# A change to a kernel

A Trainium2 kernel in raw Bass. Each change is traced through the code before it is run; then its result is given, and at the end why.

## The inputs

From the reference program:

~~~python
kernel_name = 'mk_adj_preln_d1_adj_r2_e0acf6'
_drawn_inputs = setup_inputs
def setup_inputs(seed: int=0):
    np.random.seed(seed)
    _w = jnp.asarray
    def _rec_inputs():
        import jax
        import jax.numpy as jnp
        _gk = jax.random.key(seed)
        x = -0.0002928 + 1 * jax.random.normal(jax.random.fold_in(_gk, 1), (8, 1024, 256), jnp.float32)
        _w = (1.0 + jnp.arange(1024, dtype=jnp.float32)) ** (-0.5)
        _w = _w / _w.mean()
        _pij = jnp.clip(0.0078125 * _w[:, None] * _w[None, :], 0.0, 1.0)
        _a = jax.random.uniform(jax.random.fold_in(_gk, 2), (1024, 1024)) < _pij
        _af = _a.astype(jnp.float32)
        adj = _af
        return (x, adj)
    x, adj = _rec_inputs()
    def _L0_gnn_setup():
        import jax, jax.numpy as jnp
        import numpy as np
        B, N, D, H = (4, 1024, 256, 8)
        HD = D // H
        key = jax.random.key(seed)
        ks = jax.random.split(key, 10)
        x = jax.random.normal(ks[0], (B, N, D), dtype=jnp.float32)
        adj = (jax.random.uniform(ks[1], (N, N)) < 0.1).astype(jnp.float32)
        s = 1.0 / np.sqrt(D)
        Wq = jax.random.normal(ks[2], (D, D), dtype=jnp.float32) * s
        Wk = jax.random.normal(ks[3], (D, D), dtype=jnp.float32) * s
        Wv = jax.random.normal(ks[4], (D, D), dtype=jnp.float32) * s
        Wo = jax.random.normal(ks[5], (D, D), dtype=jnp.float32) * s
        bq = jnp.zeros((D,), jnp.float32)
        bk = jnp.zeros((D,), jnp.float32)
        bv = jnp.zeros((D,), jnp.float32)
        bo = jnp.zeros((D,), jnp.float32)
        return {'x': x, 'adj': adj, 'Wq': Wq, 'bq': bq, 'Wk': Wk, 'bk': bk, 'Wv': Wv, 'bv': bv, 'Wo': Wo, 'bo': bo}
    _L0_gnn_all = _L0_gnn_setup()
    _L0_gnn_in = {k: v for k, v in _L0_gnn_all.items() if k in ('Wq', 'bq', 'Wk', 'bk', 'Wv', 'bv', 'Wo', 'bo')}
    del _L0_gnn_all
    return {'x': x, 'adj': adj, 'L0_gnn_Wq': _L0_gnn_in['Wq'], 'L0_gnn_bq': _L0_gnn_in['bq'], 'L0_gnn_Wk': _L0_gnn_in['Wk'], 'L0_gnn_bk': _L0_gnn_in['bk'], 'L0_gnn_Wv': _L0_gnn_in['Wv'], 'L0_gnn_bv': _L0_gnn_in['bv'], 'L0_gnn_Wo': _L0_gnn_in['Wo'], 'L0_gnn_bo': _L0_gnn_in['bo']}
def setup_inputs(seed=0):
    import zlib
    import numpy as np
    out = dict(_drawn_inputs(seed))
    spreads = {'L0_gnn_bq': (0.0, 0.701),
     'L0_gnn_bk': (0.0, 0.8),
     'L0_gnn_bv': (0.0, 0.1),
     'L0_gnn_bo': (0.0, 0.1)}
    factors = {}
    for name, (base, spread) in spreads.items():
        noise = np.random.default_rng([zlib.crc32(name.encode()), seed]).standard_normal(out[name].shape)
        drawn = base * np.exp(spread * noise) if base else spread * noise
        out[name] = jnp.asarray(drawn.astype(out[name].dtype))
    for name, factor in factors.items():
        out[name] = (out[name] * factor).astype(out[name].dtype)
    return out
~~~

## The kernel

This version passes the check below. Parts that the changes do not touch are left out, as marked.

~~~python
from contextlib import ExitStack
import concourse.bass as bass
from concourse import mybir
F32 = mybir.dt.float32
F32R = mybir.dt.float32r
ALU = mybir.AluOpType
ACT = mybir.ActivationFunctionType
P = 128
BANK = 512
BATCH, TOKENS, DIM, HEADS = 8, 1024, 256, 8
HEAD_DIM = DIM // HEADS
PARTS = P // HEAD_DIM
PHASES = HEADS // PARTS
TILES = TOKENS // P
DCH = DIM // P
CHUNKS = TOKENS // BANK
UNIT_TILES = 2
UNIT_Q = UNIT_TILES * P
UNIT_ROWS = UNIT_TILES * PARTS
UNITS = TILES // UNIT_TILES
ROWS = UNITS * UNIT_ROWS
BATCH_ROWS = PHASES * ROWS
BATCH_UNITS = PHASES * UNITS
RING = 4
EPS = 1e-5
MASKED = 1e9
START_MIN = 3.0e38
QK_STEPS = 2 * CHUNKS
# ... lines 29 to 43 stand in the diff
    out_v = out.rearrange("b (t p) d -> b p t d", p=P)
    adj_v = adj.rearrange("(t p) k -> p t k", p=P)
    with ExitStack() as ctx:
        def sb(name, shape, dt=F32):
            return ctx.enter_context(nc.sbuf_tensor(name, shape, dt))
        def pb(name, shape, dt=F32):
            return ctx.enter_context(nc.psum_tensor(name, shape, dt))
        def sem(name):
            return ctx.enter_context(nc.semaphore(name))
        mask = sb("mask", [P, TILES, TOKENS])
        q_stack = [sb(f"q_stack{g}", [P, PARTS, TOKENS], F32R) for g in range(PHASES)]
        k_stack = [sb(f"k_stack{g}", [P, PARTS, TOKENS], F32R) for g in range(PHASES)]
        rows = sb("rows", [P, RING, TOKENS])
        turned_p = sb("turned_p", [P, PARTS, TILES, UNIT_Q])
        hi = [sb(f"{n}_hi", [P, TOKENS], F32R) for n in "qk"]
        lo = [sb(f"{n}_lo", [P, TOKENS], F32R) for n in "qk"]
        ht = sb("ht", [P, DCH, TOKENS])
        xn = sb("xn", [P, TILES, DIM])
        v = [sb(f"v{g}", [P, TILES, P]) for g in range(PHASES)]
# ... lines 63 to 65 left out
        inv_wide = sb("inv_wide", [P, UNIT_TILES, PARTS, HEAD_DIM])
        inv_t = sb("inv_t", [P, UNIT_Q])
        ident = sb("ident", [P, P])
        bv_row = sb("bv_row", [P, DIM])
        bo_row = sb("bo_row", [P, DIM])
        bias = {n: sb(f"b{n}_col", [P, PHASES]) for n in "qk"}
        row_min = sb("row_min", [P, RING])
        row_sum = sb("row_sum", [P, 2, UNIT_ROWS])
        row_inv = sb("row_inv", [P, UNIT_ROWS])
        stats = sb("stats", [P, TILES, 6])
        mean_var = sb("mean_var", [P, TILES, 2])
        ln = {n: sb(f"ln_{n}", [P, TILES]) for n in ("neg_mean", "var", "power", "rstd", "t0", "t1", "t2")}
        ps_scores = [pb(f"ps_scores{i}", [P, TOKENS]) for i in range(2)]
        ps_turn = [pb(f"ps_turn{i}", [P, PARTS, P]) for i in range(2)]
        ps_heads = pb("ps_heads", [P, BANK])
        ps_side = pb("ps_side", [P, BANK])
        START = 1
        weights_in = sem("weights_in")
# ... lines 84 to 90 stand in the diff
        ident_ready = sem("ident_ready")
        stats_done = sem("stats_done")
        moments_done = sem("moments_done")
        ln_chain = sem("ln_chain")
        normed = sem("normed")
        scores_done = sem("scores_done")
        masked = sem("masked")
        exp_done = sem("exp_done")
        turn_a = sem("turn_a")
        turn_b = sem("turn_b")
        copied_a = sem("copied_a")
        copied_b = sem("copied_b")
        heads_done = sem("heads_done")
        inv_done = sem("inv_done")
        inv_spread = sem("inv_spread")
        inv_turned = sem("inv_turned")
        inv_copied = sem("inv_copied")
        heads_normed = sem("heads_normed")
        ht_turned = sem("ht_turned")
        ht_done = sem("ht_done")
        qk_done = sem("qk_done")
        hi_done = sem("hi_done")
        lo_done = sem("lo_done")
        v_done = sem("v_done")
        v_ready = sem("v_ready")
        o_done = sem("o_done")
        res_ready = sem("res_ready")
        out_ready = sem("out_ready")
        def row(b, g, i):
            return b * BATCH_ROWS + (g * ROWS + i)
        def unit(b, g, u):
            return b * BATCH_UNITS + (g * UNITS + u)
        def ahead(g, i, k):
            return g * ROWS + i + k
        def qk_step(b, g, s):
# ... lines 126 to 152 stand in the diff
            def load_x(b):
                sp.dma_start(xn[:], x_v[b]).then_inc(x_in, 16)
            def load_res(b, u):
                sp.dma_start(res[:, u % 2], x_v[b, :, u * UNIT_TILES:(u + 1) * UNIT_TILES, :]
                             ).then_inc(res_in[u % 2], 16)
# ... lines 158 to 171 stand in the diff
            for n, src in zip("qk", (bq, bk)):
                sp.dma_start(bias[n][:], src.rearrange("(g p) -> p g", p=P), allow_slow_non_contiguous=True).then_inc(weights_in, 16)
            for row_t, src in ((bv_row, bv), (bo_row, bo)):
                sp.dma_start(row_t[:], src.partition_broadcast(P)).then_inc(weights_in, 16)
            sp.dma_start(mask[:], adj_v).then_inc(mask_in, 16)
# ... lines 177 to 197 stand in the diff
            pool.sem_inc(inv_spread, START)
            pool.memset(ident[:], 0.0).then_inc(turn_b, RING)
            pool.wait_ge(turn_b, RING)
            pool.affine_select(out=ident[:], in_=ident[:], compare_op=ALU.not_equal, fill=1.0, base=0,
                               pattern=[[-1, P]], channel_multiplier=1).then_inc(ident_ready, 1)
            pool.memset(ln["power"][:], -0.5).then_inc(ln_chain, 1)
            pool.wait_ge(weights_in, 8 * 16)
            LN_STEPS = 7
            def own():
                pool.wait_ge(ident_ready, 1)
            def norm(b):
                base = b * LN_STEPS + 1
                count = held(pool, b * TILES + TILES)
                own()
                pool.wait_ge(moments_done, count)
                mean, var = mean_var[:, :, 0], mean_var[:, :, 1]
                pool.tensor_scalar(ln["neg_mean"][:], mean, -1.0, None, ALU.mult).then_inc(ln_chain, 1)
                pool.tensor_scalar(ln["var"][:], var, EPS, None, ALU.add).then_inc(ln_chain, 1)
# ... lines 216 to 221 left out
                count = held(pool, base + 5)
                own()
                pool.wait_ge(ln_chain, count)
# ... lines 225 to 227 left out
                count = held(pool, base + 7)
                own()
                pool.wait_ge(ln_chain, count)
                for t in range(TILES):
                    pool.tensor_scalar(xn[:, t, :], xn[:, t, :], ln["neg_mean"][:, t:t + 1],
                                       ln["rstd"][:, t:t + 1], ALU.add, ALU.mult).then_inc(normed, 1)
            norm(0)
            def body(b, last):
                for g in range(PHASES):
                    for u in range(UNITS):
                        count = held(pool, unit(b, g, u) + 1)
                        own()
                        pool.wait_ge(inv_done, count)
                        pool.wait_ge(inv_turned, count)
                        pool.tensor_copy(inv_wide[:], row_inv[:].rearrange("p (t h) -> p t h", h=PARTS)
                                         .unsqueeze(3).to_broadcast([P, UNIT_TILES, PARTS, HEAD_DIM])
                                         ).then_inc(inv_spread, 1)
                        if g == 0 and u == 1 and not last:
                            norm(b + 1)
                        if g == 0 and u == 3 or g == 1 and u < UNITS - 1:
                            k = 0 if g == 0 else u + 1
                            pool.wait_ge(res_in[k % 2], (b * (UNITS // 2) + (k // 2 + 1)) * 16)
# ... lines 250 to 256 stand in the diff
                act.wait_ge(masked, n + 1)
                u, j = m // UNIT_ROWS, m % UNIT_ROWS
                nc.scalar.activation(rows[:, m % RING, :], rows[:, m % RING, :], ACT.Exp,
                                     bias=row_min[:, m % RING:m % RING + 1], scale=-1.0,
                                     accum_out=row_sum[:, u % 2, j:j + 1]).then_inc(exp_done, 1)
            def copy_a(b, g, i):
                act.wait_ge(turn_a, row(b, g, i) + 1)
                t, h = i // PARTS % UNIT_TILES, i % PARTS
                nc.scalar.activation(turned_p[:, h, 0:PARTS, t * P:(t + 1) * P], ps_turn[0][:], ACT.Copy
                                     ).then_inc(copied_a, 1)
            def high_part(b, g, s):
                act.wait_ge(qk_done, qk_step(b, g, s) + 1)
                nc.scalar.activation(hi[s % 2][:, s // 2 * BANK:(s // 2 + 1) * BANK], ps_side[:], ACT.Identity,
                                     bias=bias["qk"[s % 2]][:, g:g + 1]).then_inc(hi_done, 1)
            def copy_ht(b, s):
# ... lines 272 to 280 stand in the diff
            for s in range(HT_STEPS):
                copy_ht(0, s)
# ... lines 283 to 305 stand in the diff
                count = held(dve, n + 1)
                dve.wait_ge(mask_ready, 1)
                dve.wait_ge(scores_done, count)
                dve.wait_ge(turn_b, count)
                nc.vector.tensor_tensor_reduce(out=rows[:, m % RING, :], in0=ps_scores[m % 2][:],
                                               in1=mask[:, qt, :], scale=1.0, scalar=START_MIN,
                                               op0=ALU.add, op1=ALU.min,
                                               accum_out=row_min[:, m % RING:m % RING + 1]).then_inc(masked, 1)
            def tile_of(m):
                return m % ROWS // PARTS
            def copy_b(b, g, i):
                dve.wait_ge(turn_b, row(b, g, i) + (RING + 1))
                t, h = i // PARTS % UNIT_TILES, i % PARTS
                nc.vector.tensor_copy(turned_p[:, h, PARTS:TILES, t * P:(t + 1) * P], ps_turn[1][:]
                                      ).then_inc(copied_b, 1)
            def low_part(b, g, s):
                dve.wait_ge(hi_done, qk_step(b, g, s) + 1)
                cols = slice(s // 2 * BANK, (s // 2 + 1) * BANK)
                nc.vector.scalar_tensor_tensor(out=lo[s % 2][:, cols], in0=ps_side[:],
                                               scalar=bias["qk"[s % 2]][:, g:g + 1],
                                               in1=hi[s % 2][:, cols].bitcast(F32),
                                               op0=ALU.add, op1=ALU.subtract).then_inc(lo_done, 1)
            def copy_v(b, g, s):
                dve.wait_ge(v_done, v_step(b, g, s) + 1)
                nc.vector.tensor_tensor(v[g][:, s * PARTS:(s + 1) * PARTS, :],
                                        ps_side[:].rearrange("p (t n) -> p t n", n=P),
                                        bv_row[:, g * P:(g + 1) * P].unsqueeze(1).to_broadcast([P, PARTS, P]),
                                        ALU.add).then_inc(v_ready, 1)
            def moments(b, t):
                if t == 0:
                    dve.wait_ge(x_in, (b + 1) * 16)
                nc.vector.bn_stats(stats[:, t, :], xn[:, t, :]).then_inc(stats_done, 1)
                count = held(dve, b * TILES + (t + 1))
# ... lines 339 to 357 stand in the diff
            dve.sem_inc(heads_normed, START)
            for t in range(TILES):
                moments(0, t)
            dve.wait_ge(weights_in, 8 * 16)
            nc.vector.tensor_scalar(w["q"][:], w["q"][:], -SCALE, None, ALU.mult).then_inc(weights_ready, 1)
            nc.vector.tensor_scalar(bias["q"][:], bias["q"][:], -SCALE, None, ALU.mult).then_inc(weights_ready, 1)
            dve.wait_ge(weights_ready, 2)
            for s in range(QK_STEPS):
                low_part(0, 0, s)
            dve.wait_ge(mask_in, 16)
            nc.vector.tensor_scalar(mask[:], mask[:], 1.0, -MASKED, ALU.subtract, ALU.mult).then_inc(mask_ready, 1)
            dve.wait_ge(mask_ready, 1)
            for s in range(V_STEPS):
# ... lines 371 to 424 stand in the diff
                    mm = nc.tensor.matmul(ps_scores[m % 2][:, c * BANK:(c + 1) * BANK],
# ... lines 426 to 441 stand in the diff
                                      ht[:, k, s // 2 * BANK:(s // 2 + 1) * BANK],
                                      start=(k == 0), stop=(k == DCH - 1))
                if k == DCH - 1:
                    mm.then_inc(qk_done, 1)
            def values(g, s, half):
                for t in range(half * 2, half * 2 + 2):
                    tok = slice((s * PARTS + t) * P, (s * PARTS + t + 1) * P)
                    for k in range(DCH):
                        mm = nc.tensor.matmul(ps_side[:, t * P:(t + 1) * P], ht[:, k, tok],
                                              w["v"][:, k, g * P:(g + 1) * P], start=(k == 0), stop=(k == DCH - 1))
                if half == 1:
                    mm.then_inc(v_done, 1)
            def turn_ht(s):
                c, k = s // DCH, s % DCH
                for t in range(PARTS):
# ... lines 457 to 463 stand in the diff
                for g in range(PHASES):
                    mm = nc.tensor.matmul(ps_side[:, t * DIM:(t + 1) * DIM], lhs[g], w["o"][:, g, :],
# ... lines 466 to 483 stand in the diff
            for s in range(HT_STEPS):
                if s:
                    pe.wait_ge(ht_done, s)
                turn_ht(s)
            pe.wait_ge(weights_ready, 2)
            pe.wait_ge(ht_done, HT_STEPS)
            for s in range(QK_STEPS):
                if s:
                    pe.wait_ge(lo_done, s)
                for k in range(DCH):
                    qk(0, 0, s, k)
            pe.wait_ge(lo_done, QK_STEPS)
            for s in range(V_STEPS):
                if s:
# ... lines 498 to 556 stand in the diff
    import numpy as _np
    import concourse.bacc as _bacc
    from concourse.bass_utils import run_bass_kernel_spmd as _run
    nc = _bacc.Bacc("TRN2", target_bir_lowering=False, num_devices=1)
    arrays, args = {}, []
    for name in _INS:
        a = _np.ascontiguousarray(inputs[name])
        arrays[f"in_{name}"] = a
        args.append(nc.dram_tensor(f"in_{name}", a.shape, mybir.dt.from_np(a.dtype), kind="ExternalInput").ap())
    args.append(nc.dram_tensor("out_0", (BATCH, TOKENS, DIM), F32, kind="ExternalOutput").ap())
    gnn_kernel(nc, *args)
    r = _run(nc, [arrays], core_ids=[0])
    return r.results[0]["out_0"]
~~~

## The check

Each version is built for the chip and then run in the instruction-level simulator with its race detector on. The run must end, and the outputs must be finite and agree with the reference within bounds. A version can fail by a data race, a semaphore race, a deadlock, NaN or inf, wrong values, a read of memory that it has not written, or a refusal by the build. The simulator fills memory that was never written with NaN and refuses most reads of bytes that still belong to an earlier tile.

## Change 1, to the kernel above

~~~diff
--- before.py
+++ after.py
@@ -29,15 +29,30 @@
 V_STEPS = TILES * P // BANK
 HT_STEPS = DCH * CHUNKS
 PREP_STEPS = HT_STEPS + QK_STEPS + V_STEPS
-BATCH_STEPS = HT_STEPS + 2 * (QK_STEPS + V_STEPS) + BATCH_UNITS + UNITS
-STACK_DMAS = 2 * PARTS * PARTS
-QK_SLOTS = {0: (0, 0), 1: (0, 1), 2: (1, 0), 3: (1, 1), 4: (2, 0), 5: (2, 1), 8: (3, 0), 9: (3, 1)}
-V_SLOTS = ({10: (0, 0), 11: (0, 1), 12: (1, 0), 13: (1, 1)},
-           {12: (0, 0), 13: (0, 1), 16: (1, 0), 17: (1, 1)})
-HT_SLOTS = {24: 0, 25: 1, 26: 2, 27: 3}
-O_SLOTS = {10: (0, 0), 11: (0, 1), 18: (1, 0), 19: (1, 1), 26: (2, 0), 27: (2, 1)}
-NORM_ROW = 1
-STATS_SLOT = 10
+HEAD_DMAS = 2 * PARTS
+SIDE = ({1: ("inv", 0, 0, 1), 2: ("qk", 0, 0, 2), 3: ("qk", 0, 1, 2), 4: ("o", 3, 0, 2), 5: ("o", 3, 1, 2),
+         6: ("qk", 1, 0, 2), 7: ("qk", 1, 1, 2), 9: ("inv", 0, 0, 1), 10: ("qk", 2, 0, 2), 11: ("qk", 2, 1, 2),
+         12: ("qk", 3, 0, 2), 13: ("qk", 3, 1, 2), 14: ("v", 0, 0, 2), 15: ("v", 0, 1, 2), 17: ("inv", 0, 0, 1),
+         18: ("v", 1, 0, 2), 19: ("v", 1, 1, 2), 20: ("ht", 0, 0, 1), 21: ("ht", 1, 0, 1), 22: ("ht", 2, 0, 1),
+         23: ("ht", 3, 0, 1), 25: ("inv", 0, 0, 1)},
+        {1: ("inv", 0, 0, 1), 2: ("qk", 0, 0, 2), 3: ("qk", 0, 1, 2), 4: ("qk", 1, 0, 2), 5: ("qk", 1, 1, 2),
+         6: ("qk", 2, 0, 2), 7: ("qk", 2, 1, 2), 9: ("inv", 0, 0, 1), 10: ("qk", 3, 0, 2), 11: ("qk", 3, 1, 2),
+         12: ("o", 0, 0, 2), 13: ("o", 0, 1, 2), 14: ("v", 0, 0, 2), 15: ("v", 0, 1, 2), 17: ("inv", 0, 0, 1),
+         18: ("v", 1, 0, 2), 19: ("v", 1, 1, 2), 20: ("o", 1, 0, 2), 21: ("o", 1, 1, 2), 25: ("inv", 0, 0, 1),
+         28: ("o", 2, 0, 2), 29: ("o", 2, 1, 2)})
+HEAD = 6
+NORM_ROW = 3
+STATS_SLOT = 8
+def side_work(g, i, first, last):
+    work = SIDE[g].get(i)
+    if work is None:
+        return None
+    kind = work[0]
+    if first and g == 0 and i < HEAD and kind in ("inv", "o"):
+        return None
+    if last and (kind == "ht" or g == 1 and kind in ("qk", "v")):
+        return None
+    return work
 def gnn_kernel(nc, x, adj, Wq, bq, Wk, bk, Wv, bv, Wo, bo, out):
     SCALE = float(HEAD_DIM) ** -0.5
     x_v = x.rearrange("b (t p) d -> b p t d", p=P)
@@ -84,7 +99,7 @@
         mask_in = sem("mask_in")
         x_in = sem("x_in")
         res_in = [sem(f"res_in{i}") for i in range(2)]
-        stacked = [sem(f"stacked{g}") for g in range(PHASES)]
+        stacked = [[sem(f"stacked{g}_{h}") for h in range(PARTS)] for g in range(PHASES)]
         out_stored = sem("out_stored")
         weights_ready = sem("weights_ready")
         mask_ready = sem("mask_ready")
@@ -126,27 +141,21 @@
             return b * (2 * QK_STEPS) + (g * QK_STEPS + s)
         def v_step(b, g, s):
             return b * (2 * V_STEPS) + (g * V_STEPS + s)
-        order = []
-        for g in range(PHASES):
-            for i in range(ROWS):
-                if i in QK_SLOTS and QK_SLOTS[i][1] == 0:
-                    order.append(("qk", g, QK_SLOTS[i][0]))
-                if i in V_SLOTS[g] and V_SLOTS[g][i][1] == 0:
-                    order.append(("v", g, V_SLOTS[g][i][0]))
-                if g == 0 and i in HT_SLOTS:
-                    order.append(("ht", g, HT_SLOTS[i]))
-                if g == 1 and i in O_SLOTS and O_SLOTS[i][1] == 0:
-                    order.append(("o", g, O_SLOTS[i][0]))
-                if i % UNIT_ROWS == UNIT_ROWS - 1:
-                    order.append(("inv", g, i // UNIT_ROWS))
-        order.append(("o", 1, UNITS - 1))
-        assert len(order) == BATCH_STEPS
         def held(eng, count):
             return count if isinstance(count, int) else eng.snap(eng.to_reg(count))
-        def batches(eng, body):
+        def slots(eng, slot, tail):
+            def rest_of(b, last):
+                for g in range(PHASES):
+                    for i in range(HEAD if g == 0 else 0, ROWS):
+                        slot(b, g, i, False, last)
+            for i in range(HEAD):
+                slot(0, 0, i, True, False)
             with eng.Fori(0, BATCH - 1) as b:
-                body(b, False)
-            body(BATCH - 1, True)
+                rest_of(b, False)
+                for i in range(HEAD):
+                    slot(b + 1, 0, i, False, False)
+            rest_of(BATCH - 1, True)
+            tail()
         block = ctx.enter_context(nc.Block())
         @block.sync
         def _(sp):
@@ -158,14 +167,14 @@
             def stack(bg, g, rows_before):
                 if rows_before is not None:
                     sp.wait_ge(scores_done, rows_before)
-                for t, dst, parts in ((0, q_stack[g], (hi[0], lo[0], hi[0], lo[0])),
-                                      (1, k_stack[g], (hi[1], hi[1], lo[1], lo[1]))):
-                    sp.wait_ge(lo_done, qk_step(bg, g, QK_STEPS - 2 + t) + 1)
-                    for r in range(PARTS):
-                        for h in range(PARTS):
+                sp.wait_ge(lo_done, qk_step(bg, g, QK_STEPS - 1) + 1)
+                for h in range(PARTS):
+                    for dst, parts in ((q_stack[g], (hi[0], lo[0], hi[0], lo[0])),
+                                       (k_stack[g], (hi[1], hi[1], lo[1], lo[1]))):
+                        for r in range(PARTS):
                             sp.dma_start(dst[r * HEAD_DIM:(r + 1) * HEAD_DIM, h, :].bitcast(F32),
                                          parts[r][h * HEAD_DIM:(h + 1) * HEAD_DIM, :].bitcast(F32)
-                                         ).then_inc(stacked[g], 16)
+                                         ).then_inc(stacked[g][h], 16)
             load_x(0)
             for n, src in zip("qkvo", (Wq, Wk, Wv, Wo)):
                 sp.dma_start(w[n][:], src.rearrange("(c p) n -> p c n", p=P)).then_inc(weights_in, 16)
@@ -177,21 +186,26 @@
             load_res(0, 0)
             load_res(0, 1)
             stack(0, 0, None)
-            def body(b, last):
-                if not last:
-                    sp.wait_ge(ht_turned, b * HT_STEPS + HT_STEPS)
-                    load_x(b + 1)
+            sp.wait_ge(ht_turned, HT_STEPS)
+            load_x(1)
+            def body(b, left):
                 stack(b, 1, row(b, 0, 0) + 1)
-                if not last:
+                if left > 1:
+                    sp.wait_ge(ht_turned, b * HT_STEPS + 2 * HT_STEPS)
+                    load_x(b + 2)
+                if left > 0:
                     stack(b + 1, 0, row(b, 1, 0))
                 for u in range(UNITS):
                     sp.wait_ge(out_ready, b * UNITS + (u + 1))
                     sp.dma_start(out_v[b, :, u * UNIT_TILES:(u + 1) * UNIT_TILES, :], res[:, u % 2]
                                  ).then_inc(out_stored, 16)
-                    if u + 2 < UNITS or not last:
+                    if u + 2 < UNITS or left > 0:
                         sp.wait_ge(out_stored, (b * UNITS + (u + 1)) * 16)
                         load_res(*((b, u + 2) if u + 2 < UNITS else (b + 1, u + 2 - UNITS)))
-            batches(sp, body)
+            with sp.Fori(0, BATCH - 2) as b:
+                body(b, 2)
+            body(BATCH - 2, 1)
+            body(BATCH - 1, 0)
             sp.wait_ge(out_stored, BATCH * UNITS * 16)
         @block.gpsimd
         def _(pool):
@@ -250,7 +264,9 @@
                             pool.tensor_tensor(res[:, k % 2], res[:, k % 2],
                                                bo_row[:].unsqueeze(1).to_broadcast([P, UNIT_TILES, DIM]),
                                                ALU.add).then_inc(res_ready, 1)
-            batches(pool, body)
+            with pool.Fori(0, BATCH - 1) as b:
+                body(b, False)
+            body(BATCH - 1, True)
         @block.scalar
         def _(act):
             def exp(m, n):
@@ -272,9 +288,9 @@
                 act.wait_ge(ht_turned, b * HT_STEPS + (s + 1))
                 c, k = s // DCH, s % DCH
                 nc.scalar.activation(ht[:, k, c * BANK:(c + 1) * BANK], ps_side[:], ACT.Relu).then_inc(ht_done, 1)
-            def copy_inv(b, g, u):
-                act.wait_ge(inv_turned, unit(b, g, u) + (1 + START))
-                act.wait_ge(heads_normed, unit(b, g, u) + START)
+            def copy_inv(turned):
+                act.wait_ge(inv_turned, turned + START)
+                act.wait_ge(heads_normed, turned - 1 + START)
                 nc.scalar.activation(inv_t[:], ps_side[:, 0:UNIT_Q], ACT.Copy).then_inc(inv_copied, 1)
             act.sem_inc(copied_a, START)
             act.wait_ge(weights_ready, 2)
@@ -283,23 +299,24 @@
             for s in range(QK_STEPS):
                 high_part(0, 0, s)
             exp(0, 0)
-            def body(b, last):
-                for g in range(PHASES):
-                    for i in range(ROWS):
-                        m = ahead(g, i, 1)
-                        if not (last and m >= BATCH_ROWS):
-                            exp(m, row(b, 0, m))
-                        if i >= 1 and QK_SLOTS.get(i - 1, (0, 0))[1] == 1 and not (last and g == 1):
-                            s = QK_SLOTS[i - 1][0]
-                            if s == 0:
-                                act.wait_ge(stacked[g], (b + 1) * (STACK_DMAS * 16))
-                            high_part(*((b, 1) if g == 0 else (b + 1, 0)), s)
-                        if g == 0 and i - 1 in HT_SLOTS and not last:
-                            copy_ht(b + 1, HT_SLOTS[i - 1])
-                        copy_a(b, g, i)
-                        if i % UNIT_ROWS == UNIT_ROWS - 1:
-                            copy_inv(b, g, i // UNIT_ROWS)
-            batches(act, body)
+            def slot(b, g, i, first, last):
+                m = ahead(g, i, 1)
+                if not (last and m >= BATCH_ROWS):
+                    exp(m, row(b, 0, m))
+                kind, s, part, parts = side_work(g, i - 1, first, last) or (None, 0, 0, 0)
+                if kind == "inv":
+                    copy_inv(unit(b, g, i // UNIT_ROWS))
+                if kind == "ht":
+                    copy_ht(b + 1, s)
+                if kind == "qk" and part == parts - 1:
+                    if s == 0:
+                        for h in range(PARTS):
+                            act.wait_ge(stacked[g][h], (b + 1) * (HEAD_DMAS * 16))
+                    high_part(*((b, 1) if g == 0 else (b + 1, 0)), s)
+                copy_a(b, g, i)
+            def tail():
+                copy_inv(BATCH * BATCH_UNITS)
+            slots(act, slot, tail)
         @block.vector
         def _(dve):
             def mask_row(m, n, qt):
@@ -339,19 +356,19 @@
                 dve.wait_ge(x_in, 16)
                 dve.wait_ge(stats_done, count)
                 nc.vector.bn_aggr(mean_var[:, t, :], stats[:, t, :]).then_inc(moments_done, 1)
-            def invert(b, g, u):
-                dve.wait_ge(exp_done, (unit(b, g, u) + 1) * UNIT_ROWS)
-                dve.wait_ge(inv_spread, unit(b, g, u) + START)
+            def invert(before, u):
+                dve.wait_ge(exp_done, before * UNIT_ROWS)
+                dve.wait_ge(inv_spread, before - 1 + START)
                 nc.vector.reciprocal(row_inv[:], row_sum[:, u % 2, :]).then_inc(inv_done, 1)
-            def norm_heads(b, g, u):
-                dve.wait_ge(inv_copied, unit(b, g, u) + 1)
-                dve.wait_ge(heads_done, unit(b, g, u) + 1)
+            def norm_heads(before, g, u):
+                dve.wait_ge(inv_copied, before)
+                dve.wait_ge(heads_done, before)
                 dst = heads_t[0][:, u * UNIT_Q:(u + 1) * UNIT_Q] if g == 0 else heads_t[1][:, u % 2, :]
                 nc.vector.tensor_tensor(dst, ps_heads[:, 0:UNIT_Q], inv_t[:], ALU.mult
                                         ).then_inc(heads_normed, 1)
-            def finish(b, u):
-                dve.wait_ge(o_done, b * UNITS + (u + 1))
-                dve.wait_ge(res_ready, b * UNITS + (u + 1))
+            def finish(count, u):
+                dve.wait_ge(o_done, count)
+                dve.wait_ge(res_ready, count)
                 nc.vector.tensor_tensor(res[:, u % 2], ps_side[:].rearrange("p (t d) -> p t d", d=DIM),
                                         res[:, u % 2], ALU.add).then_inc(out_ready, 1)
             dve.sem_inc(copied_b, START)
@@ -371,54 +388,64 @@
                 copy_v(0, 0, s)
             mask_row(0, 0, 0)
             mask_row(1, 1, 0)
-            def body(b, last):
-                for g in range(PHASES):
-                    for i in range(ROWS):
-                        m = ahead(g, i, 2)
-                        if not (last and m >= BATCH_ROWS):
-                            mask_row(m, row(b, 0, m), tile_of(m))
-                        if i >= 1 and QK_SLOTS.get(i - 1, (0, 0))[1] == 1 and not (last and g == 1):
-                            low_part(*((b, 1) if g == 0 else (b + 1, 0)), QK_SLOTS[i - 1][0])
-                        if V_SLOTS[g].get(i - 1, (0, 0))[1] == 1 and not (last and g == 1):
-                            copy_v(*((b, 1) if g == 0 else (b + 1, 0)), V_SLOTS[g][i - 1][0])
-                        if g == 1 and O_SLOTS.get(i - 1, (0, 0))[1] == 1:
-                            finish(b, O_SLOTS[i - 1][0])
-                        if g == 0 and STATS_SLOT <= i < STATS_SLOT + TILES and not last:
-                            moments(b + 1, i - STATS_SLOT)
-                        copy_b(b, g, i)
-                        if i % UNIT_ROWS == UNIT_ROWS - 2:
-                            invert(b, g, i // UNIT_ROWS)
-                        if i % UNIT_ROWS == NORM_ROW:
-                            if i > UNIT_ROWS:
-                                norm_heads(b, g, i // UNIT_ROWS - 1)
-                            elif g == 1:
-                                norm_heads(b, 0, UNITS - 1)
-                norm_heads(b, 1, UNITS - 1)
-                finish(b, UNITS - 1)
-            batches(dve, body)
+            def slot(b, g, i, first, last):
+                m = ahead(g, i, 2)
+                if not (last and m >= BATCH_ROWS):
+                    mask_row(m, row(b, 0, m), tile_of(m))
+                kind, s, part, parts = side_work(g, i - 1, first, last) or (None, 0, 0, 0)
+                if kind in ("qk", "v") and part == parts - 1:
+                    {"qk": low_part, "v": copy_v}[kind](*((b, 1) if g == 0 else (b + 1, 0)), s)
+                if kind == "o" and part == parts - 1:
+                    finish(b * UNITS + (0 if g == 0 else s + 1), s)
+                if g == 0 and STATS_SLOT <= i < STATS_SLOT + TILES and not last:
+                    moments(b + 1, i - STATS_SLOT)
+                u = i // UNIT_ROWS
+                if not (first and i < HEAD):
+                    pg, pu = (g, u - 1) if u else (1 - g, UNITS - 1)
+                    if i % UNIT_ROWS == 0:
+                        invert(unit(b, g, u), pu)
+                    if i % UNIT_ROWS == NORM_ROW:
+                        norm_heads(unit(b, g, u), pg, pu)
+                copy_b(b, g, i)
+            def tail():
+                units = BATCH * BATCH_UNITS
+                invert(units, UNITS - 1)
+                norm_heads(units, 1, UNITS - 1)
+                finish(BATCH * UNITS, UNITS - 1)
+            slots(dve, slot, tail)
         @block.tensor
         def _(pe):
-            def side_wait(b, what, g, s, last):
-                names = [o for o in order if not (last and (o[0] == "ht" or (o[1] == 1 and o[0] in ("qk", "v"))))]
-                k = names.index((what, g, s))
-                if k == 0:
-                    pe.wait_ge(v_ready, v_step(b, 0, V_STEPS - 1) + 1)
+            def side_wait(b, g, i, first, last):
+                pg, pi = g, i - 1
+                while pi >= 0 or pg == 1:
+                    if pi < 0:
+                        pg, pi = 0, ROWS - 1
+                    if side_work(pg, pi, first, last) is not None:
+                        break
+                    pi -= 1
+                if pi < 0:
+                    if first:
+                        pe.wait_ge(v_ready, V_STEPS)
+                    else:
+                        pe.wait_ge(out_ready, b * UNITS - 1)
                     return
-                kind, pg, ps = names[k - 1]
+                kind, s, _, _ = side_work(pg, pi, first, last)
                 nb, ng = (b, 1) if pg == 0 else (b + 1, 0)
                 if kind == "qk":
-                    pe.wait_ge(lo_done, qk_step(nb, ng, ps) + 1)
+                    pe.wait_ge(lo_done, qk_step(nb, ng, s) + 1)
                 elif kind == "v":
-                    pe.wait_ge(v_ready, v_step(nb, ng, ps) + 1)
+                    pe.wait_ge(v_ready, v_step(nb, ng, s) + 1)
                 elif kind == "ht":
-                    pe.wait_ge(ht_done, (b + 1) * HT_STEPS + (ps + 1))
+                    pe.wait_ge(ht_done, (b + 1) * HT_STEPS + (s + 1))
                 elif kind == "inv":
-                    pe.wait_ge(inv_copied, unit(b, pg, ps) + 1)
+                    pe.wait_ge(inv_copied, unit(b, pg, pi // UNIT_ROWS))
                 else:
-                    pe.wait_ge(out_ready, b * UNITS + (ps + 1))
-            def scores(m, n, wait_free=True):
+                    pe.wait_ge(out_ready, b * UNITS + (0 if pg == 0 else s + 1))
+            def scores(m, n, wait_free, fills):
                 g, i = m // ROWS % PHASES, m % ROWS
                 qt, h = i // PARTS, i % PARTS
+                if fills is not None:
+                    pe.wait_ge(stacked[g][h], fills * (HEAD_DMAS * 16))
                 if wait_free:
                     pe.wait_ge(masked, n - 1)
                 for c in range(CHUNKS):
@@ -426,16 +453,16 @@
                                           q_stack[g][:, h, qt * P:(qt + 1) * P],
                                           k_stack[g][:, h, c * BANK:(c + 1) * BANK], start=True, stop=True)
                 mm.then_inc(scores_done, 1)
-            def turn(b, g, i):
+            def turn(b, g, i, half):
                 n = row(b, g, i)
-                pe.wait_ge(exp_done, n + 1)
-                for half, (bank, done, copied) in enumerate(((ps_turn[0], turn_a, copied_a),
-                                                            (ps_turn[1], turn_b, copied_b))):
-                    pe.wait_ge(copied, n + START)
-                    for k in range(PARTS):
-                        kt = half * PARTS + k
-                        tr = nc.tensor.transpose(bank[:, k, :], rows[:, i % RING, kt * P:(kt + 1) * P], ident[:])
-                    tr.then_inc(done, 1)
+                bank, done, copied = ((ps_turn[0], turn_a, copied_a), (ps_turn[1], turn_b, copied_b))[half]
+                if half == 0:
+                    pe.wait_ge(exp_done, n + 1)
+                pe.wait_ge(copied, n + START)
+                for k in range(PARTS):
+                    kt = half * PARTS + k
+                    tr = nc.tensor.transpose(bank[:, k, :], rows[:, i % RING, kt * P:(kt + 1) * P], ident[:])
+                tr.then_inc(done, 1)
             def qk(b, g, s, k):
                 n = "qk"[s % 2]
                 mm = nc.tensor.matmul(ps_side[:], w[n][:, k, g * P:(g + 1) * P],
@@ -457,7 +484,9 @@
                     tr = nc.tensor.transpose(ps_side[:, t * P:(t + 1) * P],
                                              xn[:, c * PARTS + t, k * P:(k + 1) * P], ident[:])
                 tr.then_inc(ht_turned, 1)
-            def project_out(u, half):
+            def project_out(before, u, half):
+                if half == 0:
+                    pe.wait_ge(heads_normed, before + START)
                 t = half
                 q0 = u * UNIT_Q + t * P
                 lhs = (heads_t[0][:, q0:q0 + P], heads_t[1][:, u % 2, t * P:(t + 1) * P])
@@ -466,18 +495,23 @@
                                           start=(g == 0), stop=(g == PHASES - 1))
                 if half == 1:
                     mm.then_inc(o_done, 1)
-            def turn_inv():
+            def turn_inv(before):
+                pe.wait_ge(inv_spread, before + START)
                 for t in range(UNIT_TILES):
                     tr = nc.tensor.transpose(ps_side[:, t * P:(t + 1) * P],
                                              inv_wide[:, t].rearrange("p h d -> p (h d)"), ident[:])
                 tr.then_inc(inv_turned, 1)
-            def heads(g):
-                for kt in range(TILES):
+            def heads(n, before, g, half):
+                pe.wait_ge((copied_a, copied_b)[half], n + START)
+                if half == 0:
+                    pe.wait_ge(heads_normed, before - 1 + START)
+                for kt in range(half * PARTS, (half + 1) * PARTS):
                     for h in range(PARTS):
                         mm = nc.tensor.matmul(ps_heads[h * HEAD_DIM:(h + 1) * HEAD_DIM, 0:UNIT_Q],
                                               v[g][:, kt, h * HEAD_DIM:(h + 1) * HEAD_DIM],
                                               turned_p[:, h, kt, :], start=(kt == 0), stop=(kt == TILES - 1))
-                mm.then_inc(heads_done, 1)
+                if half == 1:
+                    mm.then_inc(heads_done, 1)
             pe.sem_inc(inv_turned, START)
             pe.wait_ge(ident_ready, 1)
             pe.wait_ge(normed, TILES)
@@ -498,59 +532,50 @@
                     pe.wait_ge(v_ready, s)
                 values(0, s, 0)
                 values(0, s, 1)
-            pe.wait_ge(stacked[0], STACK_DMAS * 16)
-            scores(0, 0, False)
-            scores(1, 1, False)
-            scores(2, 2)
-            def body(b, last):
-                for g in range(PHASES):
-                    for i in range(ROWS):
-                        turn(b, g, i)
-                        m = ahead(g, i, 3)
-                        if not (last and m >= BATCH_ROWS):
-                            if m % ROWS == 0:
-                                pe.wait_ge(stacked[1 - g], (b + (1 + g)) * (STACK_DMAS * 16))
-                            scores(m, row(b, 0, m))
-                        prepare = not (last and g == 1)
-                        ng = 1 - g
-                        if i in QK_SLOTS and prepare:
-                            s, k = QK_SLOTS[i]
-                            if k == 0:
-                                side_wait(b, "qk", g, s, last)
-                            qk(b, ng, s, k)
-                        if i in V_SLOTS[g] and prepare:
-                            s, half = V_SLOTS[g][i]
-                            if half == 0:
-                                side_wait(b, "v", g, s, last)
-                            values(ng, s, half)
-                        if g == 0 and i in HT_SLOTS and not last:
-                            s = HT_SLOTS[i]
-                            side_wait(b, "ht", g, s, last)
-                            if s == 0:
-                                pe.wait_ge(normed, (b + 2) * TILES)
-                            turn_ht(s)
-                        if g == 1 and i in O_SLOTS:
-                            u, half = O_SLOTS[i]
-                            if half == 0:
-                                side_wait(b, "o", g, u, last)
-                                pe.wait_ge(heads_normed, unit(b, 1, u) + (1 + START))
-                            project_out(u, half)
-                        if i % UNIT_ROWS == UNIT_ROWS - 1:
-                            u = i // UNIT_ROWS
-                            side_wait(b, "inv", g, u, last)
-                            pe.wait_ge(inv_spread, unit(b, g, u) + (1 + START))
-                            turn_inv()
-                            pe.wait_ge(copied_a, row(b, g, i) + (1 + START))
-                            pe.wait_ge(copied_b, row(b, g, i) + (1 + START))
-                            pe.wait_ge(heads_normed, unit(b, g, u) + START)
-                            heads(g)
-                side_wait(b, "o", 1, UNITS - 1, last)
-                pe.wait_ge(heads_normed, unit(b, 1, UNITS - 1) + (1 + START))
-                project_out(UNITS - 1, 0)
-                project_out(UNITS - 1, 1)
-                if not last:
-                    pe.wait_ge(out_ready, b * UNITS + UNITS)
-            batches(pe, body)
+            scores(0, 0, False, 1)
+            scores(1, 1, False, 1)
+            scores(2, 2, True, 1)
+            def slot(b, g, i, first, last):
+                n, u = row(b, g, i), i // UNIT_ROWS
+                for half in range(2):
+                    if i % UNIT_ROWS == 0 and not (first and i == 0):
+                        heads(n, unit(b, g, u), g if u else 1 - g, half)
+                    turn(b, g, i, half)
+                m = ahead(g, i, 3)
+                if not (last and m >= BATCH_ROWS):
+                    if m % ROWS < PARTS:
+                        fills = b + (1 if m < BATCH_ROWS else 2)
+                    else:
+                        fills = None
+                    scores(m, row(b, 0, m), True, fills)
+                work = side_work(g, i, first, last)
+                if work is None:
+                    return
+                kind, s, part, parts = work
+                if part == 0:
+                    side_wait(b, g, i, first, last)
+                if kind == "inv":
+                    turn_inv(unit(b, g, u))
+                elif kind == "qk":
+                    qk(b, 1 - g, s, part)
+                elif kind == "v":
+                    values(1 - g, s, part)
+                elif kind == "ht":
+                    if s == 0:
+                        pe.wait_ge(normed, (b + 2) * TILES)
+                    turn_ht(s)
+                else:
+                    project_out(unit(b, g, 0) if g == 0 else unit(b, 1, s) + 1, s, part)
+            def tail():
+                b, units = BATCH - 1, BATCH * BATCH_UNITS
+                for half in range(2):
+                    heads(BATCH * BATCH_ROWS, units, 1, half)
+                pe.wait_ge(out_ready, BATCH * UNITS - 1)
+                turn_inv(units)
+                pe.wait_ge(inv_copied, units)
+                for half in range(2):
+                    project_out(units, UNITS - 1, half)
+            slots(pe, slot, tail)
 _INS = ["x", "adj", "L0_gnn_Wq", "L0_gnn_bq", "L0_gnn_Wk", "L0_gnn_bk", "L0_gnn_Wv", "L0_gnn_bv",
         "L0_gnn_Wo", "L0_gnn_bo"]
 def kernel(**inputs):
~~~

### Trace

1. The diff in order.
   - Constants: `SIDE`, `HEAD = 6`, `NORM_ROW = 3`, `STATS_SLOT = 8` and `side_work` replace the old slot tables.
   - `stacked` becomes one semaphore per phase and head.
   - `batches` becomes `slots`, which peels the first 6 rows of batch 0.
   - SP: `stack` goes head by head, `load_x` moves to two batches ahead, and the last two batches are peeled. Pool: only its loop is rewritten.
   - ACT: `copy_inv` moves into a side slot (`ps_side`, `inv_t`).
   - DVE: `invert`, `norm_heads` and `finish` take counts (`row_inv`, `ps_heads`, `res`, `out_ready`).
   - PE: `side_wait` walks `SIDE` backwards. `heads` runs in halves between the halves of `turn`. `scores` waits per head. A `tail` is added.

2. Constants: TILES 8, PARTS 4, UNIT_ROWS 8, UNITS 4, ROWS 32, BATCH_ROWS 64, BATCH_UNITS 8, HEAD_DMAS 8.

3. Per-head stacking. `stack` issues 2 x 4 DMAs for each h on `stacked[g][h]`, so one fill is 8*16.
   - `scores` waits when `m % ROWS < PARTS`, where h = m%32. At slot (0,0,0) m=3 gives `fills` 1 on `stacked[0][3]`. At (b,0,29) m=32 gives `stacked[1][0]` with b+1. At (b,1,29) m=64 gives b+2 on `stacked[0][0]`.
   - Later rows reuse the same heads. ACT waits for all four heads before `high_part` with s=0, so `hi` and `lo` are not overwritten under the DMAs.
   - `stack(b + 1, 0, row(b, 1, 0))` waits for every score of phase 0. These close.

4. Interleaved `heads`. At slot (b,g,8), `heads` half 0 waits `copied_a >= n + START`, which is all n earlier copies plus the initial 1. It reads `turned_p` for kt 0..3.
   - `turn` half 0 follows on PE, and `copy_a` waits for its `turn_a`. The Trainium skill states that matmuls start and complete in program order, so the overwrite of `turned_p` follows the read. Half 1 is alike through `copied_b` and `turn_b`.
   - The accumulation in `ps_heads` stays open while transposes go to `ps_turn`, which is a different bank, so no written-bits are cleared there.
   - `heads_normed >= before - 1 + START` frees `ps_heads`. This closes.

5. Inverse chain. `invert(before, pu)` waits `exp_done >= before * 8`.
   - For the unit finished at row 8, before=1 and it waits for 8 exps and `inv_spread >= 1`, which is START. Pool then waits `inv_done >= 1` and `inv_turned >= 1`, also START.
   - PE at slot 9 waits `inv_spread >= 2`. ACT waits `inv_turned >= 2` and `heads_normed >= 1`. DVE at slot 11 waits `inv_copied >= 1` and `heads_done >= 1`.
   - The numbers agree, and the order of slots forms no cycle.

6. x loads. `load_x(1)` follows `ht_turned >= 4`. In the loop, `load_x(b + 2)` waits for 4b+8, which is the turn of batch b+1, made in batch b at slots 20 to 23. `moments(b + 1, ...)` waits `x_in >= (b+2)*16`. The readers of the old `xn` are done by then. This closes.

7. The peel boundary. `for i in range(HEAD): slot(0, 0, i, True, False)` covers rows 0..5 with first=True. `rest_of` then starts batch 0 at row 6 with first=False. `side_work` suppresses "inv" and "o" only when `first and g == 0 and i < HEAD`.
   - On PE the side item of slot i runs in slot i: slots 4 and 5 hold ("o",3,0,2) and ("o",3,1,2), and both are suppressed in batch 0.
   - On DVE the consumer looks one slot back: `side_work(g, i - 1, first, last)`. The item at 5 is therefore looked up in slot 6. Is it still suppressed there?

8. At DVE slot (0,0,6), called from `rest_of` inside the loop with b=0, the call is `side_work(0, 5, False, False)`. It returns ("o",3,1,2), because first is False. Then `part == parts - 1` holds and `finish(b * UNITS + 0, 3)` runs with a count of 0.
   - `dve.wait_ge(o_done, count)` and `dve.wait_ge(res_ready, count)` ask for at least 0, so neither holds anything.
   - The instruction reads `ps_side` and `res[:, 1]`, writes `res[:, 1]` and increments `out_ready`. No output projection has taken place in batch 0, so this `finish` is spurious. In later batches the same code is right: b*4 is the count of the real last unit of the preceding batch.

9. What orders its accesses in batch 0?
   - `res[:, 1]` is filled by `load_res(0, 1)` on `res_in[1]`. That semaphore is waited on by Pool for k=1, in its phase 1 work. DVE waits on `res_ready >= 0`, so that wait does not order the DVE read and write against the DMA's write.
   - `stacked[0]`, which other engines have waited on, counts other DMAs. The Trainium skill says issue on one queue does not order two DMAs' completion; whether those counts still prove that `res` has landed is not settled here.

10. `ps_side` in the same slot. PE slot 6 holds ("qk",1,0,2), and `side_wait(0, 0, 6, False, False)` looks at pi=5, finds "o", and waits `out_ready >= 0`, which is empty.
    - PE's slot 6 turn waits `copied_b >= 7`, which is `copy_b` of row 5, before DVE slot 6. Its scores for m=9 wait `masked >= 8`, met by the mask rows 0..7.
    - Neither covers `finish` in DVE slot 6. So the matmul `qk(0, 1, 1, 0)` writes `ps_side` while DVE may read that bank. This is a PE write and a VectorE read of one bank with no order.
    - The earlier `low_part` read in DVE slot 4 precedes `copy_b(5)` on the DVE queue, so PE's wait for `copied_b >= 7` covers it.

11. Consequences further on. `out_ready` is one ahead for the rest of the run. SP's first `sp.wait_ge(out_ready, b * UNITS + (u + 1))` at b=0, u=0 passes on the spurious increment and stores `res[:, 0]` without its real `finish`. Values would also be wrong, but only after the unordered accesses have been met.

12. The other ends. In the peeled slots (b+1,0,0..5) of the loop, first=False is right, since a preceding batch exists. The tail's `out_ready >= 31`, `inv_copied >= 64` and `finish(32, 3)` fit 64 units and 32 outputs, apart from the extra increment.

13. Weighing. The space is unchanged apart from semaphores (8 in place of 2), and the new operands have legal shapes. The one decisive fault is the consumer at slot 6 of batch 0, which the peel of 6 rows misses. It is met early, on every schedule, and it first shows as accesses that no semaphore orders: `ps_side` against PE's `qk`. Wrong values rank second. The forecast is a data race.

Verdict before the run: it fails with a data race (chance of passing: 4 in 100).

### Result

The version failed with a data race.

~~~text
PsumBankConflict: PSUM bank conflict (core 0): PE WRITE(ps_side) and the earlier DVE READ(ps_side) both use PSUM bank 7, partitions 0-31, and nothing orders them: the earlier instruction is DVE instruction #51 and engine PE is only synchronized with DVE instructions through #48.
Prior Instruction I-1542 : DVE TensorTensor wait:S[res_ready]>=R[DVE_tmp_1538] out=[dt.float32@res_set+512:[[1024, 128], [1, 512]]] in=[dt.float32@ps_side_set:[[512, 128], [1, 512]], dt.float32@res_set+512:[[1024, 128], [1, 512]]] op=AluOpType.add  update:S[out_ready]++1
Current Instruction I-2983 :  PE Matmult wait:S[out_ready]>=R[PE_tmp_2980] out=[dt.float32@ps_side_set:[[512, 128], [1, 512]]] in=[dt.float32@ht_set:[[2048, 128], [1, 512]], dt.float32@wk_set+128:[[512, 128], [1, 128]]] start_tensor_calc=True stop_tensor_calc=False tile_size=(128, 128) tile_position=(0, 0) 
~~~

## Trying a fix

Steps 7 to 10 found it: DVE #51, the add waiting on `res_ready`, is the spurious `finish` at slot 6, and PE's `wk` matmul writing `ps_side` passed `out_ready` at zero. PE knows DVE only through #48. The peel must also cover slot 6, where item 5 is consumed.

~~~diff
--- before.py
+++ after.py
@@ -41,5 +41,5 @@
          18: ("v", 1, 0, 2), 19: ("v", 1, 1, 2), 20: ("o", 1, 0, 2), 21: ("o", 1, 1, 2), 25: ("inv", 0, 0, 1),
          28: ("o", 2, 0, 2), 29: ("o", 2, 1, 2)})
-HEAD = 6
+HEAD = 7
 NORM_ROW = 3
 STATS_SLOT = 8
~~~

Slot 6 of batch 0 now runs with `first` true on all three engines. DVE skips item 5, and `side_wait` walks back to the item at 3 and waits on `lo_done`. Slot 7 onward looks back to `qk` items, never suppressed. Later batches keep their order, and `out_ready` ends at 32. The unrolled slot adds no new `last` case. What remains is a second fault that this early one hid, in the loop, tail or semaphore waits. Chance of passing: 84 in 100.

The patched version passed the check.

The pass confirms that slot 6 belongs in the peel; the patched version was not run on a chip. It cures the fault: the spurious `finish` and its increment are gone, and PE's wait falls on real work. Nothing of the change is given up; one more slot of batch 0 is unrolled. The try's "Slot 7 onward looks back to `qk` items" is too wide: slot 10 looks back to item 9, which is `"inv"`. That does no harm, because `side_work` suppresses `"inv"` and `"o"` for `first` only below `HEAD`, and rows 7 and 8 hold neither kind. The second fault that the try left open did not show in the run. The printed code shows no other place to mend.

## Why change 1 failed

The deciding rule is in the code: an item that `first` suppresses must also be suppressed in the look-back at it, so the peel must reach one row past the last such item. An item of another kind may be looked up across the end of the peel, as item 6 is in slot 7 of the patched version, because its answer does not depend on `first`. Before the change `O_SLOTS` was read only for `g == 1`, and the last unit was projected and finished at the end of its own batch, so batch 0 had no item to suppress.

A chip could be harmed: the extra `out_ready` lets SP store `res[:, 0]` early, and the Trainium skill's PSUM page says that a TensorE write overlapping a VectorE read in one bank and quadrant raises `PSUM_COLLISION` (not run).

The trace in hindsight. Steps 7, 8 and 10 decided it: the look-back across the peel, the zero counts, and the empty `out_ready` wait before `qk`. The recounted numbers hold, `copied_b >= 7` and `masked >= 8` among them.

The message confirms the `ps_side` pair of step 10. It does not name `res[:, 1]` against `load_res`, which step 9 left open. The early store of step 11 was not run to. The patched version has neither.

To carry over. When peeled iterations suppress work by a flag and a consumer looks one iteration back, check the first iteration after the peel: the producer's row and its consumer's row must agree on whether the work exists. A wait there with a count of 0 orders nothing, so check that nothing depends on it.
